# Two-stage mixture-of-experts image block with self-correlation, layer norms and 3x3 convolution

A Trainium2 kernel in raw Bass, and a series of changes to it. Each change is traced through the code, then its result is given.

The kernel keeps eight images as 128 partitions by 2304 columns, works on six chunks of 384 columns, and gives each engine its own ordered list of steps. For each chunk PE and ACT form the amplified channels `amp`, DVE multiplies them by shifted copies, and PE reduces the products in PSUM, from where ACT copies them to `yraw`. The L1 factors go through `rl1` and the two slots of `rl1sq`, are split into a high and a low row in `rl1rows`, and PE spreads them over the partitions with `half_sel`. DVE scales `yraw` by them before `fc`, and layer norms, a routed mixture, a convolution and a second gated mixture follow. All order between engines comes from hand-written semaphore counts, and the eight PSUM banks are shared out between the steps through tables such as `LN_BANK` and `FC_BANK`.

## The inputs

The reference program's inputs, by name, type and shape:

~~~text
x: float32 [8, 64, 24, 24]
L0_conv_w11: float32 [32, 64]
L0_conv_g1: float32 [32]
L0_conv_b1: float32 [32]
L0_conv_m1: float32 [32]
L0_conv_v1: float32 [32]
L0_conv_w12: float32 [64, 496]
L0_conv_g2: float32 [64]
L0_conv_b2: float32 [64]
L0_conv_m2: float32 [64]
L0_conv_v2: float32 [64]
L0_conv_wfc: float32 [64, 128]
L0_conv_bfc: float32 [64]
L0_ffn_Wr: float32 [64, 8]
L0_ffn_br: float32 [8]
L0_ffn_W1: float32 [8, 64, 128]
L0_ffn_b1: float32 [8, 128]
L0_ffn_W2: float32 [8, 128, 64]
L0_ffn_b2: float32 [8, 64]
L0_ffn_gamma: float32 [64]
L0_ffn_beta: float32 [64]
L1_conv_w: float32 [64, 64, 3, 3]
L1_ffn_Wg: float32 [64, 8]
L1_ffn_bg: float32 [8]
L1_ffn_W1: float32 [8, 64, 256]
L1_ffn_b1: float32 [8, 256]
L1_ffn_W2: float32 [8, 256, 64]
L1_ffn_b2: float32 [8, 64]
~~~

## The kernel

This version passes the check below. Parts that the changes do not touch are left out, as marked.

~~~python
from contextlib import ExitStack
import numpy as np
import concourse.bass as bass
from concourse import mybir
BATCH, CH, HT, WD = 8, 64, 24, 24
PIX = HT * WD
MID = 32
EXP = 8
F0 = 128
F1 = 256
HID = F1 // 128
PAIRS = BATCH // 2
COLS = PAIRS * PIX
BANK = 384
TILE = 128
NT = COLS // TILE
NCH = COLS // BANK
CT = BANK // TILE
GROUPS = 2
GCH = NCH // GROUPS
GCOLS = COLS // GROUPS
GTILES = NT // GROUPS
GN = 2 * GTILES
PIECES = 4
PIECE = BANK // PIECES
STATS = 3
STAT = BANK // STATS
HALFPIX = PIX // 2
ROWS = HT // 2
GT = 4
TAPS = 9
PADW = WD + 2
PADN = (HT + 2) * PADW
CAPACITY = -(-BATCH * PIX * 5 // (4 * EXP))
UNITS = EXP * HID
TEAM = 2
TEAMS = EXP // TEAM
BLOCKS = F1 // 64
# ... lines 39 to 41 left out
ALU = mybir.AluOpType
ACT = mybir.ActivationFunctionType
AX = mybir.AxisListType.X
EARLY = {
# ... lines 46 to 53 left out
LATE = {
# ... lines 55 to 57 left out
def places(table):
    out, at = {}, 0
    for name, n in table.items():
        out[name] = (at, at + n)
        at += n
    return out, at
def chunk(c):
    return slice(c * BANK, (c + 1) * BANK)
def tiles(c):
    return range(CT * c, CT * (c + 1))
def chunks_for(p):
    return -(-(p + 1) * PIX // BANK)
def chunks_under(q):
    return -(-(SPANS[q][0] + SPANS[q][1]) // BANK)
def images_for(c):
    return -(-(c + 1) * BANK // PIX)
def images_in(c):
    return c * BANK // PIX
def pieces(c):
    out, a = [], c * BANK
    while a < (c + 1) * BANK:
        p, y0 = a // PIX, a % PIX // WD
        ny = min(HT - y0, ((c + 1) * BANK - a) // WD)
        out.append((p, y0, ny))
        a += ny * WD
    return out
RT_SUM, RT_L1, RT_SOFT1, RT_PICKED, RT_L2, RT_IDX, RT_DIFF, RT_WD, RT_WB, RT_WDT, RT_B2 = 1, 3, 5, 11, 12, 13, 15, 21, 22, 23, 24
GT_LOGITS, GT_APART, GT_ALL = 1, 9, 18
GATE_PIECES = 4
FAR = 3e38
SPANS = [(0, 512), (512, 512), (1024, 512), (1536, 512), (2048, 256)]
STEPS = len(SPANS) * TEAMS * BLOCKS
RING = 2
HELD = 4
BOTH_FROM = 7
GATE_LOADS = [[(0, 2), (2, 4), (4, 8)]] + [[(0, 8)]] * (len(SPANS) - 1)
LN_BANK = [[6, 7, 5, 0, 1, 6], [7, 6, 7, 6, 7, 5]]
BATCHES = [[[0], [1, 2], [3, 4, 5]], [[0, 1, 2], [3, 4], [5]]] + [[[0, 1, 2], [3, 4, 5]]] * 3
ROWS_AT = [0, 3, 6, 6, 6]
SUMS_BANK = [[6, 7, 0], [7, 6, 5]]
AMP_BANK = [2, 3]
Y_BANK = [4, 0]
FC_BANK = [5, 1]
SLOTS = 8
TURNED_BANK = [5, 7]
GROUP_BANK = [0, 6]
CONV_PAIR = [1, 2, 3, 3]
LOGIT_BANK = [5, 6]
TURN_BANK = [6, 7]
def batch_of(i, c):
    return next(b for b, cs in enumerate(BATCHES[i]) if c in cs)
ROOTED = [(0, 0), (0, 1), (0, 2), (1, 0), (1, 1), (1, 2), (2, 1), (3, 0), (3, 1), (4, 0)]
def rooted_by(i, b):
    return len([k for k in range(b + 1) if (i, k) in ROOTED])
def sums_bank(i, b):
    return SUMS_BANK[i][b] if i < 2 else ln_bank(i, BATCHES[i][b][1])
def same_bank(i, c):
    return max([k for k in range(c) if ln_bank(i, k) == ln_bank(i, c)], default=None)
def ln_bank(i, c):
    if (i, c) == (3, 2):
        return GROUP_BANK[1]
    return LN_BANK[i][c] if i < 2 else GROUP_BANK[c // GCH] + (c % GCH + i) % 2
def second_mixture():
    at = [(q, g, b) for q in range(len(SPANS)) for g in range(TEAMS) for b in range(BLOCKS)]
    out = [("hidden", *at[n]) for n in range(2)]
    for n in range(0, STEPS, 2):
        out += [("hidden", *at[k]) for k in range(n + 2, min(n + 4, STEPS))] + [("down", *at[k]) for k in (n, n + 1)]
    return out
ORDER = {
# ... lines 127 to 143 left out
        l1 0, l1 1, products 0 3, amplify 3, products 1 3, fc 0, fc 1, amplify 4, l1 2, l1 3, products 2 3, amplify 5, products 3 3, fc 2, fc 3, moments 1 0,
        moments 1 1, moments 1 2, l1 4, l1 5, root 1 0, products 4 3, products 5 3, fc 4, fc 5, moments 1 3, moments 1 4, moments 1 5, root 1 1, root 1 2,
        router, select 0, hidden0 0, select_scaled 0, hidden0 1, hidden0 2, hidden0 3, select 1, hidden0 4, select_scaled 1, hidden0 5, hidden0 6, hidden0 7,
        hidden0 8, hidden0 9, moments 2 0, moments 2 1, moments 2 2, hidden0 10, hidden0 11, hidden0 12, hidden0 13, hidden0 14, hidden0 15, table 0,
        moments 3 0, square 3 1, square 3 2, copy 3 1, copy 3 2, moments 2 3, root 3 0, moments 2 4, moments 2 5, root 2 1, moments 4 0, square 3 3,
        moments 4 1, square 4 2, copy 4 2, copy 3 3, root 4 0, moments 3 4, moments 3 5, root 3 1, table 1, mix 3, gate 0 2, mix 7, moments 4 3, moments 4 4,
        moments 4 5, mix 10, gate 1 2, mix 60,
    """,
    "DVE": """
        root 0 0, constants, spread 0 0, root 0 1, spread 0 1, spread 0 2, l1 0, root 0 2, shifted 0, shifted 1, shifted 2, shifted 3, spread 0 3, spread 0 4,
        l1 1, shifted 4, shifted 5, spread 0 5, shifted 6, shifted 7, l1_split 0, shifted 8, shifted 9, l1_split 1, spread_l1 0, l1 2, shifted 10, shifted 11, shifted 12, shifted 13,
        shifted 14, shifted 15, shifted 16, shifted 17, shifted 18, shifted 19, shifted 20, l1 3, shifted 21, shifted 22, shifted 23, spread_l1 1, shifted 24,
        shifted 25, fc 0, l1_split 2, fc 1, l1_split 3, l1 4, shifted 26, shifted 27, shifted 28, shifted 29, shifted 30, shifted 31, shifted 32, spread_l1 2, spread_l1 3, shifted 33,
        shifted 34, shifted 35, shifted 36, shifted 37, fc 2, shifted 38, shifted 39, shifted 40, l1 5, shifted 41, shifted 42, shifted 43, shifted 44, l1_split 4,
        shifted 45, shifted 46, l1_split 5, shifted 47, root 1 0, fc 3, spread_l1 4, spread 1 0, spread_l1 5, spread 1 1, spread 1 2, fc 4, fc 5, center_w2, root 1 1, root 1 2,
        spread 1 3, spread 1 4, spread 1 5, router, down0 0 1, down0 1 1, root 2 0, spread 2 0, spread 2 1, spread 2 2, down0 2 1, down0 3 1, root 3 0, spread 3 0, spread 3 1, spread 3 2, root 2 1, conv 0, spread 2 3,
        spread 2 4, conv 1, spread 2 5, root 4 0, spread 4 0, spread 4 1, spread 4 2, root 3 1, gate 0 0, gate 0 1, gate 0 2, gate 0 3, turn_all 0,
        spread 3 3, spread 3 4, spread 3 5, conv 2, mix 1, conv 3, mix 1, root 4 1, mix 1, spread 4 3, spread 4 4, spread 4 5, mix 1, gate 1 0, gate 1 1,
        gate 1 2, gate 1 3, mix 1, turn_all 1, mix 15,
    """,
}
def order(engine):
    mix = iter([step for step in second_mixture()
                if engine == "PE" or (engine == "ACT" and step[0] == "hidden")
                or (engine == "DVE" and step[0] == "down" and step[3] == BLOCKS - 1)])
    out = []
    for entry in ORDER[engine].split(","):
        name, *at = entry.split() or [""]
        at = [int(a) for a in at]
        if name == "mix":
            out += [next(mix) for _ in range(at[0])]
        elif name:
            out.append((name, *at))
    return out
def build(nc, x, early_in, mix0_in, late_in, gates_hbm, out):
# ... lines 179 to 182 left out
    with ctx:
        def sb(name, shape, dt=F32):
            return ctx.enter_context(nc.sbuf_tensor(name, shape, dt))
        def sem(name):
            return ctx.enter_context(nc.semaphore(name))
# ... lines 188 to 190 left out
        def E(name, rows=128):
            return early[0:rows, at_e[name][0]:at_e[name][1]]
        def M(name, rows=128):
            return mix0[0:rows, at_m[name][0]:at_m[name][1]]
        def L(name, rows=128):
            return late[0:rows, at_l[name][0]:at_l[name][1]]
        X = sb("X", [128, COLS])
        D = sb("D", [128, COLS])
        Q = sb("Q", [128, COLS])
        N = sb("N", [128, COLS])
# ... lines 201 to 206 left out
        fill = sb("fill", [128, 128])
        eps = sb("eps", [128, 2])
        bnw = sb("bnw", [128, 8])
        unread = sb("unread", [128, 1])
        amp = sb("amp", [128, NCH, 2, BANK])
        amp_flat = amp[:, :, :, :].rearrange("p c h n -> p (c h n)")
        moved = sb("moved", [128, SLOTS, 2, BANK])
        rl1 = sb("rl1", [32 * PIECES, PIECE])
        rl1sq = sb("rl1sq", [32 * PIECES, 2, PIECE])
        rl1high = sb("rl1high", [32 * PIECES, PIECE], F32R)
        rl1rows = sb("rl1rows", [32 * PIECES, 2, PIECE], F32R)
        half_sel = sb("half_sel", [32 * PIECES, PIECES, 128], F32R)
        h1 = sb("h1", [128, 4, PIX])
        gram = h1[:, :, 0:BANK]
        yraw = sb("yraw", [128, COLS])
        w1sel = sb("w1sel", [128, PAIRS, 2, F0])
        h0 = amp_flat[:, 0:COLS].rearrange("p (s n) -> p s n", s=4)
        tmp = [D[:, 0:512], D[:, 512:1024]]
        w2sum = sb("w2sum", [128, EXP + 1])
        imsum = sb("imsum", [128, 2, PAIRS])
        msum = sb("msum", [128, 2, BATCH])
# ... lines 228 to 250 left out
        PS = ctx.enter_context(nc.psum_tensor("PS", [128, 8, 512], F32))
        def pair(k, n=BANK, lo=0, hi=128):
            return PS[lo:hi, 2 * k:2 * k + 2, 0:n]
        def psum(bank):
            return PS[:, bank, 0:BANK]
        def cols(t, c):
            return t[:, chunk(c)]
        def icols(t, p, lo=0, hi=128):
            return t[lo:hi, p * PIX:(p + 1) * PIX].rearrange("p (j n) -> p j n", j=2)
        def two(t):
            return t.rearrange("p (j n) -> p j n", j=2)
# ... lines 262 to 267 left out
        root = sem("root")
        rows_zero, sel_zero, sel_done = sem("rows_zero"), sem("sel_zero"), sem("sel_done")
        LN = [{k: sem(f"ln{i}_{k}") for k in
               ("centered", "squared", "copied", "summed", "rooted", "inverted", "spread", "normed")}
              for i in range(5)]
        amp_mm, amp_done = sem("amp_mm"), sem("amp_done")
        moved_in = [sem(f"moved_in{i}") for i in range(SLOTS)]
        moved_sw = [sem(f"moved_sw{i}") for i in range(SLOTS)]
        l1_mm, l1_max, l1_inv, l1_sq, l1_bc = sem("l1_mm"), sem("l1_max"), sem("l1_inv"), sem("l1_sq"), sem("l1_bc")
        l1_high, l1_rows, half_done = sem("l1_high"), sem("l1_rows"), sem("half_done")
        turned_mm, gram_done, y_mm, y_copied = sem("turned_mm"), sem("gram_done"), sem("y_mm"), sem("y_copied")
        y_scaled, y_act, fc_mm, x1_done = sem("y_scaled"), sem("y_act"), sem("fc_mm"), sem("x1_done")
        rt, rt_pe, rt_act = sem("rt"), sem("rt_pe"), sem("rt_act")
        w2_less = sem("w2_less")
        sel_w1, sel_w1p, sel_w2, sel_b1 = sem("sel_w1"), sem("sel_w1p"), sem("sel_w2"), sem("sel_b1")
        sel_w2p, sel_b1p = sem("sel_w2p"), sem("sel_b1p")
        f0_mm, f0_act, f0_out, f0_res = sem("f0_mm"), sem("f0_act"), sem("f0_out"), sem("f0_res")
        x2_done = sem("x2_done")
        img0 = sem("img0")
# ... lines 287 to 294 left out
        def down_bank(m):
            return 6 if m >= BOTH_FROM and m % 2 else 4
        def ring(n):
            return (n + 1) % RING
        def hid(n, half):
            return h2[n // 2 % 2][:, 2 * (n % 2) + half, :]
        def hidden0_pair(n):
            return (0, 1, 3)[n % 3] if n < 8 else (1, 3)[n % 2]
        ov = out.rearrange("(h p) c y z -> h c p (y z)", h=2)
        xv = x.rearrange("(h p) c y z -> p h c (y z)", h=2)
        def landed_by(n):
            return 32 * ((n // GT + 1) // 2)
# ... lines 307 to 330 left out
            def gates_to_hbm(g):
                sp.wait_ge(gT_done, 3 * (g + 1))
                dst = gates_hbm[:, GCOLS * g:GCOLS * (g + 1)].rearrange("e (q k n) -> k e q n", q=3, k=3)
                for k in range(3):
                    sp.dma_start(dst[k], gT[32 * k:32 * k + 2 * EXP]).then_inc(gates_out[g], 16)
                sp.wait_ge(gates_out[g], 48)
            def gates_over_channels(q):
                a, n = SPANS[q]
                for k, (e0, e1) in enumerate(GATE_LOADS[q]):
                    for half in range(2):
                        src = gates_hbm[EXP * half + e0:EXP * half + e1, a:a + n].unsqueeze(0).to_broadcast([64, e1 - e0, n])
                        sp.dma_start(gB[q % 2][64 * half:64 * half + 64, e0:e1, 0:n], src).then_inc(gB_in[q][k], 16)
# ... lines 343 to 366 left out
        def _(pe):
# ... lines 368 to 402 left out
            def unread(n):
                bank, read, count = spare[-1]
                pe.wait_ge(filled, 1)
                pe.wait_ge(read, count)
                for _ in range(n):
                    pe.matmul(PS[:, bank, BANK:BANK + 128], fill[:, :], fill[:, :], start=len(spare) == 1, stop=True, skip_group_check=True)
            def warm(n):
                pe.wait_ge(filled, 1)
                pe.wait_ge(first_ld, 16)
                pe.wait_ge(amp_done, 2 * NCH)
                for _ in range(n):
                    pe.matmul(PS[:, AMP_BANK[1], 0:256], fill[:, :], early[:, 0:256], start=True, stop=True, skip_group_check=True)
            def root_(i, b):
# ... lines 416 to 424 left out
                for k in range(STATS):
                    for j, c in enumerate(cs):
                        a = c * BANK + k * STAT
                        mm = pe.matmul(PS[32 * j:32 * j + 32, bank, BANK:BANK + STAT], mean[:, k], Q[:, a:a + STAT],
                                       start=k == 0, stop=k == STATS - 1, skip_group_check=True)
                mm.then_inc(LN[i]["summed"], 1)
            def spread(i, c):
                b = batch_of(i, c)
                cs = BATCHES[i][b]
                if (i, c) == (0, 0):
                    pe.wait_ge(rows_zero, 1)
                    pe.wait_ge(sel_done, GCH)
                pe.wait_ge(LN[i]["inverted"], b + 1)
                if i != 2:
                    pe.wait_ge(LN[i]["copied"], cs[-1] + 1)
                if (i, c) == (2, GCH):
                    pe.wait_ge(LN[3]["normed"], GCH)
                if i == 3 and c >= GCH:
                    pe.wait_ge(gT_done, 3)
                k = same_bank(i, c)
                if k in cs:
                    pe.wait_ge(LN[i]["normed"], k + 1)
                for k in range(STATS):
                    mm = pe.matmul(PS[:, ln_bank(i, c), k * STAT:(k + 1) * STAT], stat_sel[:, cs.index(c), k],
                                   rows[:, ROWS_AT[i] + b, :], start=True, stop=True, skip_group_check=True)
                mm.then_inc(LN[i]["spread"], 1)
            def amplify(c):
                pe.wait_ge(rows_ld, 16)
                pe.wait_ge(LN[0]["normed"], c + 1)
                if c > 0:
                    pe.wait_ge(amp_done, 2 * c)
                    pe.wait_ge(l1_max, c)
                for half in range(2):
                    q = slice(64 * half, 64 * half + 64)
                    pe.matmul(psum(AMP_BANK[half]), E("w11")[q], N[q, chunk(c)], start=True, stop=True).then_inc(amp_mm, 1)
            def l1(c):
                pe.wait_ge(early_ld, 16)
                pe.wait_ge(amp_done, 2 * c + 2)
                w = E("l1_sum").rearrange("p (k m) -> p k m", k=PIECES)
                for half in range(2):
                    for k in range(PIECES):
                        mm = pe.matmul(PS[32 * k:32 * k + 32, AMP_BANK[0], BANK:BANK + PIECE], w[:, half], amp[:, c, half, k * PIECE:(k + 1) * PIECE],
                                       start=half == 0, stop=half == 1, skip_group_check=True)
                mm.then_inc(l1_mm, 1)
                if c == NCH - 1:
                    spare.append((AMP_BANK[0], l1_max, NCH))
            def turned(t):
                pe.wait_ge(early_ld, 16)
                pe.wait_ge(amp_done, 2)
                pe.wait_ge(LN[0]["normed"], 3)
                w = E("turned").rearrange("p (t m) -> p t m", t=GT)[:, t]
                for half in range(2):
                    if t:
                        pe.wait_ge(gram_done, 2 * (t - 1) + half + 1)
                    pe.matmul(psum(TURNED_BANK[half]), w, amp[:, 0, half, :], start=True, stop=True).then_inc(turned_mm, 1)
            def products(c, t):
                pe.wait_ge(gram_done, 8 * c + 2 * t + 2)
                if t == 0 and c == 1:
                    pe.wait_ge(LN[0]["normed"], 4)
                elif t == 0 and c > 1:
                    pe.wait_ge(y_copied, c - 1)
                w = E("w12").rearrange("p (t o) -> p t o", t=GT)[:, t]
                for half in range(2):
                    mm = pe.matmul(PS[64 * half:64 * half + 64, Y_BANK[c % 2], 0:BANK], w, gram[:, 2 * (t % 2) + half, :],
                                   start=t == 0, stop=t == GT - 1, skip_group_check=True)
                mm.then_inc(y_mm, 1)
                if t == GT - 1 and Y_BANK[c % 2] == spare[-1][0]:
                    spare.append((4, y_copied, c + 1))
            def spread_l1(c):
                pe.wait_ge(l1_rows, c + 1)
                if c == 0:
                    pe.wait_ge(half_done, 1)
                    pe.wait_ge(gram_done, 2 * GT)
                if c < 2:
                    pe.wait_ge(LN[0]["normed"], (3, 5)[c])
                else:
                    pe.wait_ge(x1_done, c - 1)
                for k in range(PIECES):
                    mm = pe.matmul(PS[:, FC_BANK[c % 2], k * PIECE:(k + 1) * PIECE], half_sel[:, k], rl1rows[:, c % 2, :], start=True, stop=True,
                                   skip_group_check=True)
                mm.then_inc(l1_bc, 1)
            def fc(c):
                pe.wait_ge(y_act, c + 1)
                pe.matmul(psum(FC_BANK[c % 2]), E("wfcx"), N[:, chunk(c)], start=True, stop=False)
                pe.matmul(psum(FC_BANK[c % 2]), E("wfcy"), yraw[:, chunk(c)], start=False, stop=True).then_inc(fc_mm, 1)
            def route_logits():
                pe.wait_ge(mix0_ld, 16)
                pe.wait_ge(rt, RT_SUM)
                for a in range(2):
                    mm = pe.matmul(PS[0:8, 4, 0:8], msum[:, a, :], M("wr"), start=a == 0, stop=a == 1)
                mm.then_inc(rt_pe, 1)
            def route_loads():
                pe.wait_ge(rt, RT_SOFT1)
                pe.matmul(PS[0:8, 4, 8:16], M("ones8", 8)[:, 0:8], r8[:, 4, :], start=True, stop=True).then_inc(rt_pe, 1)
            def route_picks():
                pe.wait_ge(rt, RT_PICKED)
                pe.matmul(PS[:, 4, 16:32], M("ones8", 8), pickd[:, 0, :, :].rearrange("p b c -> p (b c)"),
                          start=True, stop=True).then_inc(rt_pe, 1)
            def weights():
                pe.wait_ge(rt, RT_WD)
                pe.matmul(PS[:, 5, 32:48], M("ones8", 8), pickd[:, 1, :, :].rearrange("p b c -> p (b c)"),
                          start=True, stop=True)
                pe.matmul(PS[0:8, 5, 0:8], r8[:, 14, :], M("eye8", 8), start=True, stop=True,
                          skip_group_check=True).then_inc(rt_pe, 1)
            def bias():
                pe.wait_ge(rt, RT_WDT)
                pe.wait_ge(w2_less, 4)
                for half in range(2):
                    mm = pe.matmul(PS[64 * half:64 * half + 64, 5, 16:16 + PAIRS], M("b2", 8), wdT[:, PAIRS * half:PAIRS * half + PAIRS],
                                   start=True, stop=True, skip_group_check=True)
                mm.then_inc(rt_pe, 1)
            def hidden0(n):
                p, k = n // 4, n // 2 % 2
# ... lines 538 to 573 left out
            def conv(p):
                pe.wait_ge(late_ld, 16)
                pe.wait_ge(LN[3]["normed"], chunks_for(p))
                if p == 0:
                    pe.wait_ge(f0_act, 4 * PAIRS)
                elif p == 1:
                    pe.wait_ge(f0_res, PAIRS)
                elif p == 2:
                    pe.wait_ge(LN[3]["normed"], NCH)
                else:
                    pe.wait_ge(x3_done, p)
                w = L("conv").rearrange("p (t o) -> p t o", t=TAPS)
                iv = img[:, p, :].rearrange("p (y z) -> p y z", z=PADW)
                for tap in range(TAPS):
                    dy, dx = tap // 3, tap % 3
                    for half in range(2):
                        q = slice(64 * half, 64 * half + 64)
                        for j in range(2):
                            o = 64 * (half ^ j)
                            mm = pe.matmul(PS[o:o + 64, 2 * CONV_PAIR[p] + j, 0:HALFPIX], w[q, tap, :],
                                           iv[q, j * ROWS + dy:j * ROWS + dy + ROWS, dx:dx + WD],
                                           start=tap == 0, stop=tap == TAPS - 1, skip_group_check=True)
                mm.then_inc(conv_mm, 1)
                if CONV_PAIR[p] == 2:
                    spare.append((4, x3_done, p + 1))
            def logits(g, k):
                pe.wait_ge(late_ld, 16)
                pe.wait_ge(x3_done, PAIRS // GROUPS * (g + 1))
                pe.wait_ge(LN[4]["normed"], GCH * (g + 1) if g else k + 1)
                for t in tiles(GCH * g + k):
                    n = 2 * (t - GTILES * g)
                    mm = pe.matmul(PS[:, LOGIT_BANK[g], EXP * n:EXP * (n + 2)], N[:, t * TILE:(t + 1) * TILE], L("wg"), start=True, stop=True)
                if k == GCH - 1:
                    mm.then_inc(lg_mm, 1)
            def turn_all(g):
                pe.wait_ge(gt, GT_ALL * (g + 1))
                if g == 0:
                    pe.wait_ge(LN[3]["copied"], NCH)
                else:
                    pe.wait_ge(LN[4]["normed"], NCH)
                for t in range(GTILES):
                    mm = pe.matmul(PS[32 * (t % 3):32 * (t % 3) + 32, TURN_BANK[g], t // 3 * TILE:(t // 3 + 1) * TILE],
                                   gw_flat[:, 2 * EXP * t:2 * EXP * (t + 2)], E("ident"), start=True, stop=True, skip_group_check=True)
                mm.then_inc(gT_mm, 3)
            def hidden(q, g, b):
                n = (TEAMS * q + g) * BLOCKS + b
                a, w = SPANS[q]
                pe.wait_ge(late_ld, 16)
                pe.wait_ge(LN[4]["normed"], chunks_under(q))
                if n < RING:
                    pe.wait_ge(x3_done, PAIRS // GROUPS)
                    if n == 1:
                        pe.wait_ge(LN[4]["normed"], GCH)
                else:
                    pe.wait_ge(f1_act, n - RING + 1)
# ... lines 629 to 666 left out
        def _(act):
            def load_table(function):
                act.activation(unread[:, :], eps[:, 0:1], function)
            def constants():
                for p in range(PAIRS):
                    act.dma_start(X[64:128, p * PIX:(p + 1) * PIX], xv[p, 1]).then_inc(x_in[p], 16)
                act.wait_ge(epsset, 1)
                load_table(ACT.Sqrt)
                act.wait_ge(first_ld, 16)
                act.activation(bnw[:, 0:1], E("bn1")[:, 3:4], ACT.Sqrt, bias=eps[:, 1:2]).then_inc(bn_a, 1)
                act.activation(bnw[:, 4:5], E("bn2")[:, 3:4], ACT.Sqrt, bias=eps[:, 1:2]).then_inc(bn_a, 1)
            def moments(i, c):
                if i == 2:
                    act.wait_ge(f0_res, images_for(c))
                    act.activation(cols(Q, c), cols(D, c), ACT.Square).then_inc(LN[2]["squared"], 1)
                    return
                square(i, c)
                copy(i, c)
            def square(i, c):
                act.wait_ge(LN[i]["centered"], c + 1)
                act.activation(cols(Q, c), psum(ln_bank(i, c)), ACT.Square).then_inc(LN[i]["squared"], 1)
            def copy(i, c):
                act.wait_ge(LN[i]["centered"], c + 1)
                act.activation(cols(D, c), psum(ln_bank(i, c)), ACT.Copy).then_inc(LN[i]["copied"], 1)
            def root_(i, b):
                n = 32 * len(BATCHES[i][b])
                e = 0 if i in (0, 3) else 1
                act.wait_ge(LN[i]["summed"], b + 1)
                act.activation(roots[0:n, ROWS_AT[i] + b, :], PS[0:n, sums_bank(i, b), BANK:BANK + STAT], ACT.Sqrt,
                               bias=eps[0:n, e:e + 1]).then_inc(LN[i]["rooted"], 1)
                if (i, b) == (1, 2):
                    load_table(ACT.Exp)
            def table(function):
                load_table((ACT.Sqrt, ACT.Gelu)[function])
            def amplify(c):
                act.wait_ge(fold, 2)
                for half in range(2):
                    act.wait_ge(amp_mm, 2 * c + half + 1)
                    act.activation(amp[:, c, half, :], psum(AMP_BANK[half]), ACT.Relu, bias=bnw[:, 3:4],
                                   scale=bnw[:, 2:3]).then_inc(amp_done, 1)
            def l1(c):
                act.wait_ge(l1_inv, c + 1)
                act.activation(rl1sq[:, c % 2, :], rl1sq[:, c % 2, :], ACT.Square).then_inc(l1_sq, 1)
                act.wait_ge(l1_sq, c + 1)
                if c > 0:
                    act.wait_ge(l1_rows, c)
                act.activation(rl1high[:, :], rl1sq[:, c % 2, :], ACT.Copy, scale=E("stat_low")).then_inc(l1_high, 1)
            def products(c, t):
                if t == GT - 1:
                    act.wait_ge(y_mm, GT * (c + 1))
                    act.activation(cols(yraw, c), psum(Y_BANK[c % 2]), ACT.Copy).then_inc(y_copied, 1)
            def fc(c):
                act.wait_ge(y_scaled, c + 1)
                act.activation(cols(yraw, c), cols(yraw, c), ACT.Relu, bias=bnw[:, 7:8], scale=bnw[:, 6:7]).then_inc(y_act, 1)
            def router():
                act.wait_ge(rt, RT_L1)
                act.activation(r8[:, 3, :], r8[:, 0, :], ACT.Exp, bias=r8[:, 1, 0:1], accum_out=r8[:, 2, 0:1]).then_inc(rt_act, 1)
                act.wait_ge(rt, RT_L2)
                act.activation(r8[:, 7, :], r8[:, 6, :], ACT.Exp, accum_out=r8[:, 2, 1:2]).then_inc(rt_act, 1)
                load_table(ACT.Gelu)
                act.wait_ge(rt, RT_DIFF)
                act.activation(r8[:, 12, 1:2], r8[:, 12, 0:1], ACT.Tanh, scale=0.5).then_inc(rt_act, 1)
            def select(p):
                act.wait_ge(rt, RT_IDX)
                act.wait_ge(w2_less, 4)
                w2b1 = M("w2b1").rearrange("p (e n) -> p e n", e=EXP)
                for half in range(2):
                    b = PAIRS * half + p
                    for k in range(2):
                        n = 2 * (2 * p + half) + k
                        e = act.value_load(picki[0:1, 2 * b + k:2 * b + k + 1], min_val=0, max_val=EXP - 1)
                        act.activation(w2b1sel[:, n, :], w2b1[:, bass.ds(e, 1), :], ACT.Copy).then_inc(sel_b1, 1)
            def select_scaled(p):
                for half in range(2):
# ... lines 741 to 747 left out
            def hidden0(n):
                p, k, half = n // 4, n // 2 % 2, n % 2
                act.wait_ge(f0_mm, n + 1)
                act.wait_ge((sel_b1, sel_b1p)[p // 2], 2 * (2 * (p % 2) + half) + k + 1)
                if n >= 4:
                    act.wait_ge(f0_out, 2 * (p - 1) + k + 1)
                act.activation(two(h0[:, 2 * k + half, :]), pair(hidden0_pair(n), HALFPIX), ACT.Gelu,
                               bias=w2b1sel[:, 2 * (2 * p + half) + k, CH:CH + 1]).then_inc(f0_act, 1)
            def gate(g, k):
                if k == 2:
                    act.wait_ge(gt, GT_ALL * g + GT_APART)
                    act.activation(apart[:, 1, :], apart[:, 0, :], ACT.Tanh, scale=0.5).then_inc(gt_act, 1)
# ... lines 760 to 781 left out
        def _(pool):
            pool.dma_start(X[0:64, 0:PIX], xv[0, 0]).then_inc(first_x, 16)
            pool.memset(stat_sel[:, :, :, :].bitcast(F32), 0.0).then_inc(sel_zero, 1)
            pool.memset(img[:, :, :].rearrange("p b n -> p (b n)"), 0.0).then_inc(img0, 1)
            pool.wait_ge(sel_zero, 1)
            pool.wait_ge(img0, 1)
            pool.wait_ge(rows_ld, 16)
            for j in range(GCH):
                one = slice(32 * j, 32 * j + 32)
                pool.tensor_copy(stat_sel[one, j], E("stat_rows")[one].rearrange("p (k m) -> p k m", k=STATS)).then_inc(sel_done, 1)
            pool.wait_ge(sel_done, GCH)
            pool.wait_ge(early_ld, 16)
            pool.tensor_copy(half_sel[:, :, :], E("half_rows").rearrange("p (k m) -> p k m", k=PIECES)).then_inc(half_done, 1)
            for c in range(1, NCH):
                for t in range(GT):
                    behind = GT * c + t - 2
                    if behind >= GT:
                        pool.wait_ge(moved_in[behind % SLOTS], landed_by(behind))
                    if (c, t) == (1, GT - 1):
                        pool.wait_ge(still, 1)
                    shift_group(pool, moved_sw, c, t, (2, 3))
            pool.wait_ge(img0, 1)
            pool.wait_ge(mix0_ld, 16)
            pool.wait_ge(rt, RT_IDX)
            for p in range(PAIRS):
                b = PAIRS + p
                w1 = M("w1").rearrange("p (e f) -> p e f", e=EXP)
                for k in range(2):
                    e = pool.value_load(picki[0:1, 2 * b + k:2 * b + k + 1], min_val=0, max_val=EXP - 1)
                    pool.tensor_copy(w1sel[64:128, p, k, :], w1[64:128, bass.ds(e, 1), :]).then_inc(sel_w1p, 1)
            pool.wait_ge(sel_w1p, 2 * PAIRS)
            pool.wait_ge(w2_less, 4)
            w2b1 = M("w2b1").rearrange("p (e n) -> p e n", e=EXP)
            for p in range(PAIRS // 2, PAIRS):
                for half in range(2):
                    b = PAIRS * half + p
                    for k in range(2):
                        n = 2 * (2 * (p - PAIRS // 2) + half) + k
                        e = pool.value_load(picki[0:1, 2 * b + k:2 * b + k + 1], min_val=0, max_val=EXP - 1)
                        pool.tensor_copy(w2b1sel[:, 2 * PAIRS + n, :], w2b1[:, bass.ds(e, 1), :]).then_inc(sel_b1p, 1)
                        pool.wait_ge(sel_b1p, n + 1)
                        pool.wait_ge(rt, RT_WB)
# ... lines 824 to 826 left out
        def _(ve):
# ... lines 828 to 835 left out
            def then(ins, s=rt):
                ins.then_inc(s, 1)
                step[s.name] = step.get(s.name, 0) + 1
                ve.wait_ge(s, step[s.name])
# ... lines 840 to 874 left out
            def high_and_low(i, b, n, y):
                then(ve.tensor_scalar(high[0:n], y, E("stat_low")[0:n], None, ALU.mult), root)
                ve.tensor_tensor(rows[0:n, ROWS_AT[i] + b, :], y, high[0:n].bitcast(F32), ALU.subtract).then_inc(LN[i]["inverted"], 1)
            def spread(i, c):
# ... lines 879 to 888 left out
                if i == 1:
                    for p, y0, ny in pieces(c):
                        a, n = p * PIX + y0 * WD, ny * WD
                        k = 0 if y0 == 0 else 1
                        last = ve.scalar_tensor_tensor(out=N[:, a:a + n], in0=PS[:, ln_bank(1, c), a - c * BANK:a - c * BANK + n], scalar=1.0,
                                                       in1=D[:, a:a + n], op0=ALU.mult, op1=ALU.mult, accum_out=imsum[:, k, p:p + 1])
                    last.then_inc(LN[1]["normed"], 1)
                elif i == 3:
                    ve.wait_ge(img0, 1)
                    for p, y0, ny in pieces(c):
                        a, n = p * PIX + y0 * WD, ny * WD
                        iv = img[:, p, :].rearrange("p (y z) -> p y z", z=PADW)
                        last = ve.tensor_tensor(iv[:, 1 + y0:1 + y0 + ny, 1:1 + WD],
                                                PS[:, ln_bank(3, c), a - c * BANK:a - c * BANK + n].rearrange("p (y z) -> p y z", z=WD),
                                                D[:, a:a + n].rearrange("p (y z) -> p y z", z=WD), ALU.mult)
                    last.then_inc(LN[3]["normed"], 1)
                else:
                    ve.tensor_tensor(cols(N, c), psum(ln_bank(i, c)), cols(D, c), ALU.mult).then_inc(LN[i]["normed"], 1)
            def l1(c):
                ve.wait_ge(l1_mm, c + 1)
                if c > 0:
                    ve.wait_ge(l1_inv, c)
                if c > 1:
                    ve.wait_ge(l1_bc, c - 1)
                ve.tensor_scalar(rl1[:, :], PS[0:32 * PIECES, AMP_BANK[0], BANK:BANK + PIECE], 1e-12, None, ALU.max).then_inc(l1_max, 1)
                ve.wait_ge(l1_max, c + 1)
                q = rl1sq[:, c % 2, :]
                ve.reciprocal(q, rl1[:, :]).then_inc(l1_inv, 1)
            def l1_split(c):
                ve.wait_ge(l1_high, c + 1)
                if c > 1:
                    ve.wait_ge(l1_bc, c - 1)
                ve.tensor_tensor(rl1rows[:, c % 2, :], rl1sq[:, c % 2, :], rl1high[:, :].bitcast(F32), ALU.subtract).then_inc(l1_rows, 1)
            def shifted(n):
                c, t, half = n // 8, n // 2 % 4, n % 2
                k = GT * c + t
                ve.wait_ge(amp_done, 2 * c + 2)
                if c == 0:
                    ve.wait_ge(turned_mm, n + 1)
                    src = psum(TURNED_BANK[half])
                else:
                    ve.wait_ge(moved_in[k % SLOTS], landed_by(k))
                    ve.wait_ge(moved_sw[k % SLOTS], landed_by(k))
                    src = moved[:, k % SLOTS, half, :]
                if n >= 4:
                    ve.wait_ge(y_mm, n // 2 - 1)
                ve.tensor_tensor(gram[:, 2 * (t % 2) + half, :], src, amp[:, c, half, :],
                                 ALU.mult).then_inc(gram_done, 1)
            def spread_l1(c):
                ve.wait_ge(y_copied, c + 1)
                ve.wait_ge(l1_bc, c + 1)
                ve.tensor_tensor(cols(yraw, c), psum(FC_BANK[c % 2]), cols(yraw, c), ALU.mult).then_inc(y_scaled, 1)
            def fc(c):
                ve.wait_ge(fc_mm, c + 1)
                ve.scalar_tensor_tensor(out=cols(X, c), in0=psum(FC_BANK[c % 2]), scalar=E("bfc"), in1=cols(X, c),
                                        op0=ALU.add, op1=ALU.add).then_inc(x1_done, 1)
            def center_w2():
                ve.wait_ge(mix0_ld, 16)
                w2b1 = M("w2b1").rearrange("p (e n) -> p e n", e=EXP)
                ve.tensor_reduce(w2sum[:, 0:EXP], w2b1[:, :, 0:CH], AX, ALU.add).then_inc(w2_less, 1)
                ve.tensor_reduce(w2sum[0:8, EXP:EXP + 1], M("b2", 8), AX, ALU.add).then_inc(w2_less, 1)
                ve.wait_ge(w2_less, 2)
                ve.scalar_tensor_tensor(out=w2b1[:, :, 0:CH], in0=w2sum[:, 0:EXP].unsqueeze(2).to_broadcast([128, EXP, CH]), scalar=-1.0 / CH,
                                        in1=w2b1[:, :, 0:CH], op0=ALU.mult, op1=ALU.add).then_inc(w2_less, 1)
                ve.scalar_tensor_tensor(out=M("b2", 8), in0=w2sum[0:8, EXP:EXP + 1].to_broadcast([8, CH]), scalar=-1.0 / CH,
                                        in1=M("b2", 8), op0=ALU.mult, op1=ALU.add).then_inc(w2_less, 1)
            def router():
                ve.wait_ge(mix0_ld, 16)
                ve.wait_ge(LN[1]["normed"], NCH)
                each = [128, 2, 2, PAIRS]
                then(ve.tensor_tensor(msum[:, :, :].rearrange("p a (h b) -> p a h b", h=2), imsum[:, :, :].unsqueeze(2).to_broadcast(each),
# ... lines 960 to 1015 left out
            def pick_w1(b, k):
                w1 = M("w1").rearrange("p (e f) -> p e f", e=EXP)
                ve.wait_ge(mix0_ld, 16)
                e = ve.value_load(picki[0:1, 2 * b + k:2 * b + k + 1], min_val=0, max_val=EXP - 1)
                ve.tensor_copy(w1sel[0:64, b, k, :], w1[0:64, bass.ds(e, 1), :]).then_inc(sel_w1, 1)
            def down0(p, k):
                if k == 1:
                    ve.wait_ge(f0_out, 2 * p + 2)
                    ve.scalar_tensor_tensor(out=icols(D, p), in0=pair(2, HALFPIX), scalar=b2sel[:, p:p + 1],
                                            in1=icols(N, p), op0=ALU.add, op1=ALU.add).then_inc(f0_res, 1)
# ... lines 1026 to 1072 left out
            def turn_all(g):
                if g:
                    ve.wait_ge(gates_out[0], 48)
                ve.wait_ge(gT_mm, 3 * (g + 1))
                ve.tensor_copy(gT[:, :, :], PS[0:96, TURN_BANK[g], 0:3 * TILE].rearrange("p (q n) -> p q n", q=3)).then_inc(gT_done, 3)
            def down(q, g, b):
# ... lines 1079 to 1088 left out
                for r in range(TEAM):
                    e = TEAM * g + r
                    ve.scalar_tensor_tensor(out=tmp[r][:, 0:w], in0=PS[:, down_bank(m) + r, 0:w], scalar=L("b2")[:, e:e + 1],
                                            in1=gB[q % 2][:, e, 0:w], op0=ALU.add, op1=ALU.mult).then_inc(o_mul, 1)
                for r in range(TEAM):
                    ve.wait_ge(o_mul, TEAM * m + r + 1)
                    if r:
                        ve.wait_ge(o_add, TEAM * m + r)
                    ve.tensor_tensor(X[:, a:a + w], tmp[r][:, 0:w], X[:, a:a + w], ALU.add).then_inc(o_add, 1)
            part = {"constants": constants, "root": root_, "spread": spread,
                    "l1": l1, "l1_split": l1_split, "shifted": shifted, "spread_l1": spread_l1, "fc": fc,
                    "center_w2": center_w2, "router": router, "down0": down0, "conv": conv, "gate": gate, "turn_all": turn_all, "down": down}
            for name, *at in order("DVE"):
                if name in part:
                    part[name](*at)
def halves(a):
    return np.concatenate([a, a], axis=0)
def column(v):
    return np.reshape(v, (-1, 1))
def blockdiag(a):
    out = np.zeros((128, 128), np.float32)
    out[0:64, 0:64] = a
    out[64:128, 64:128] = a
    return out
def pack(table, parts):
    at, n = places(table)
    out = np.zeros((128, n), np.float32)
    for name, (a, b) in at.items():
        part = np.asarray(parts[name])
        part = part.reshape(part.shape[0], -1)
        out[0:part.shape[0], a:b] = part
    return out
def shift_of(t, s):
    return GT * t + s + 1
# ... lines 1123 to 1134 left out
def packed(v):
    piece_mean = np.zeros((2, 64, STATS, 2, 16), np.float32)
    stat_rows = np.zeros((4, 2, 16, STATS, 2, 64), np.float32)
    for k in range(STATS):
        for half in range(2):
            piece_mean[half, :, k, :, 2 * k + half] = 1 / CH
            stat_rows[:, :, 2 * k + half, k, half, :] = 1
    l1_sum = np.zeros((128, PIECES, 32), np.float32)
    half_rows = np.zeros((4, 32, PIECES, 2, 64), np.float32)
    for k in range(PIECES):
        l1_sum[:, k, k] = l1_sum[:, k, 16 + k] = MID / 128
        for half in range(2):
            half_rows[k, half, k, half, :] = half_rows[k, 16 + half, k, half, :] = 1
    turned = np.zeros((128, GT, 4, MID), np.float32)
    for t in range(GT):
        for s in range(4):
            for i in range(MID):
                turned[shift_of(t, s) + i, t, s, i] = 1
    wg = np.zeros((2, 64, 2, EXP), np.float32)
    wg[0, :, 0] = wg[1, :, 1] = v["L1_ffn_Wg"]
    diag = np.zeros((8, BATCH, 2), np.float32)
    diag[np.arange(8), np.arange(8)] = 1
# ... lines 1157 to 1198 left out
def kernel(**inputs):
# ... lines 1200 to 1205 left out
    aps = [nc.dram_tensor(name, a.shape, F32, kind="ExternalInput").ap() for name, a in arrays.items()]
    out = nc.dram_tensor("out", (BATCH, CH, HT, WD), F32, kind="ExternalOutput").ap()
    gates_hbm = nc.dram_tensor("gates_hbm", (2 * EXP, COLS), F32, kind="Internal").ap()
# ... lines 1209 to 1211 left out
~~~

## The check

Each version is built for the chip and then run in the instruction-level simulator with its race detector on. The run must end, and the outputs must be finite and agree with the reference within bounds. A version can fail by a data race (a PSUM bank conflict among them), a semaphore race, a deadlock, NaN or inf, wrong values, a read of memory that it has not written, or a refusal by the build. The simulator fills memory that was never written with NaN and refuses most reads of bytes that still belong to an earlier tile.

## Change 1, to the kernel above

~~~diff
--- before.py
+++ after.py
@@ -150,12 +150,12 @@
         moments 4 5, mix 10, gate 1 2, mix 60,
     """,
     "DVE": """
-        root 0 0, constants, spread 0 0, root 0 1, spread 0 1, spread 0 2, l1 0, root 0 2, shifted 0, shifted 1, shifted 2, shifted 3, spread 0 3, spread 0 4,
-        l1 1, shifted 4, shifted 5, spread 0 5, shifted 6, shifted 7, l1_split 0, shifted 8, shifted 9, l1_split 1, spread_l1 0, l1 2, shifted 10, shifted 11, shifted 12, shifted 13,
-        shifted 14, shifted 15, shifted 16, shifted 17, shifted 18, shifted 19, shifted 20, l1 3, shifted 21, shifted 22, shifted 23, spread_l1 1, shifted 24,
-        shifted 25, fc 0, l1_split 2, fc 1, l1_split 3, l1 4, shifted 26, shifted 27, shifted 28, shifted 29, shifted 30, shifted 31, shifted 32, spread_l1 2, spread_l1 3, shifted 33,
-        shifted 34, shifted 35, shifted 36, shifted 37, fc 2, shifted 38, shifted 39, shifted 40, l1 5, shifted 41, shifted 42, shifted 43, shifted 44, l1_split 4,
-        shifted 45, shifted 46, l1_split 5, shifted 47, root 1 0, fc 3, spread_l1 4, spread 1 0, spread_l1 5, spread 1 1, spread 1 2, fc 4, fc 5, center_w2, root 1 1, root 1 2,
+        root 0 0, constants, spread 0 0, root 0 1, spread 0 1, spread 0 2, l1 0, root 0 2, shifted 0, shifted 1, shifted 2, shifted 3, l1_split 0, spread 0 3, spread 0 4,
+        l1 1, shifted 4, shifted 5, spread 0 5, shifted 6, l1_split 1, shifted 7, shifted 8, shifted 9, spread_l1 0, l1 2, shifted 10, shifted 11, shifted 12, l1_split 2, shifted 13,
+        shifted 14, shifted 15, shifted 16, shifted 17, shifted 18, shifted 19, shifted 20, l1 3, shifted 21, shifted 22, l1_split 3, shifted 23, spread_l1 1, shifted 24,
+        shifted 25, fc 0, fc 1, l1 4, shifted 26, shifted 27, shifted 28, l1_split 4, shifted 29, shifted 30, shifted 31, shifted 32, spread_l1 2, spread_l1 3, shifted 33,
+        shifted 34, shifted 35, shifted 36, shifted 37, fc 2, shifted 38, shifted 39, shifted 40, l1 5, shifted 41, shifted 42, l1_split 5, shifted 43, shifted 44,
+        shifted 45, shifted 46, shifted 47, root 1 0, fc 3, spread_l1 4, spread 1 0, spread_l1 5, spread 1 1, spread 1 2, fc 4, fc 5, center_w2, root 1 1, root 1 2,
         spread 1 3, spread 1 4, spread 1 5, router, down0 0 1, down0 1 1, root 2 0, spread 2 0, spread 2 1, spread 2 2, down0 2 1, down0 3 1, root 3 0, spread 3 0, spread 3 1, spread 3 2, root 2 1, conv 0, spread 2 3,
         spread 2 4, conv 1, spread 2 5, root 4 0, spread 4 0, spread 4 1, spread 4 2, root 3 1, gate 0 0, gate 0 1, gate 0 2, gate 0 3, turn_all 0,
         spread 3 3, spread 3 4, spread 3 5, conv 2, mix 1, conv 3, mix 1, root 4 1, mix 1, spread 4 3, spread 4 4, spread 4 5, mix 1, gate 1 0, gate 1 1,
@@ -789,7 +789,6 @@
             for j in range(GCH):
                 one = slice(32 * j, 32 * j + 32)
                 pool.tensor_copy(stat_sel[one, j], E("stat_rows")[one].rearrange("p (k m) -> p k m", k=STATS)).then_inc(sel_done, 1)
-            pool.wait_ge(sel_done, GCH)
             pool.wait_ge(early_ld, 16)
             pool.tensor_copy(half_sel[:, :, :], E("half_rows").rearrange("p (k m) -> p k m", k=PIECES)).then_inc(half_done, 1)
             for c in range(1, NCH):
~~~

The change moves all `l1_split` entries earlier in the DVE list, moves `l1_split 2` and `l1_split 3` well forward, and drops the Pool's wait on `sel_done` before it fills `half_sel`. Two things are to be checked: whether ACT can signal each `l1_high` count without work queued behind the waiting `l1_split`, and whether `stat_sel` is complete before PE reads it.

`l1_split(0)` waits for `l1_high` at 1 from ACT's `l1(0)`. From `l1 0` onward the only `amplify` entries of the ACT list are `amplify 3`, `4` and `5`, so `amplify 2` comes earlier. PE's `amplify(2)` waits for `l1_max` at 2, and `l1 1` now stands behind `l1_split 0`. That is a deadlock, but one that shows only once every engine has stopped.

PE's `spread(0, 0)` keeps `pe.wait_ge(sel_done, GCH)`. Three copies add one each and `GCH` is 3, so PE reads a complete `stat_sel`.

On the Pool, the `stat_sel` copy for j = 1 reads partitions 32 to 63 of `early`, and the `half_sel` copy reads all 128. The Q7 cores share out an instruction's partitions 16 at a time from its first, so 32 to 47 fall to core 0, then to core 2. The Trainium skill's GPSIMD page says that consecutive Pool instructions are no barrier between cores. Only `early_ld` now stands between, so two cores can read one partition block at once, unordered, which the race detector refuses even for two reads. The copy needs only memsets and loads, so this race is met first.

Verdict: it fails with a data race.

Result: the version failed with a data race.

~~~text
RaceCondition: Serialization hazard (Pool instruction with Q7 core 0 reading SBUF partitions 32-47 then Pool instruction with Q7 core 2 reading SBUF partitions 32-47): the earlier instruction is Pool instruction #9 and engine Pool is only synchronized with Pool instructions through #7 when the current instruction issues; two Q7 cores both reading, or both writing, the same 16 SBUF partitions at the same time can corrupt data and hang the Pool engine (seen on trn2 hardware). Make the Pool engine wait for the earlier instruction's completion before it issues the current one.
Earlier instruction:
I-2995 :  PL TensorCopy out=[dt.float32r@stat_sel_set+37248:[[1152, 32], [1, 384]]] in=[dt.float32@early_set+81450:[[2538, 32], [1, 384]]]  update:S[sel_done]++1
Current instruction:
[cut]
~~~

## Change 2, to the kernel above

~~~diff
--- before.py
+++ after.py
@@ -150,12 +150,12 @@
         moments 4 5, mix 10, gate 1 2, mix 60,
     """,
     "DVE": """
-        root 0 0, constants, spread 0 0, root 0 1, spread 0 1, spread 0 2, l1 0, root 0 2, shifted 0, shifted 1, shifted 2, shifted 3, spread 0 3, spread 0 4,
-        l1 1, shifted 4, shifted 5, spread 0 5, shifted 6, shifted 7, l1_split 0, shifted 8, shifted 9, l1_split 1, spread_l1 0, l1 2, shifted 10, shifted 11, shifted 12, shifted 13,
-        shifted 14, shifted 15, shifted 16, shifted 17, shifted 18, shifted 19, shifted 20, l1 3, shifted 21, shifted 22, shifted 23, spread_l1 1, shifted 24,
-        shifted 25, fc 0, l1_split 2, fc 1, l1_split 3, l1 4, shifted 26, shifted 27, shifted 28, shifted 29, shifted 30, shifted 31, shifted 32, spread_l1 2, spread_l1 3, shifted 33,
-        shifted 34, shifted 35, shifted 36, shifted 37, fc 2, shifted 38, shifted 39, shifted 40, l1 5, shifted 41, shifted 42, shifted 43, shifted 44, l1_split 4,
-        shifted 45, shifted 46, l1_split 5, shifted 47, root 1 0, fc 3, spread_l1 4, spread 1 0, spread_l1 5, spread 1 1, spread 1 2, fc 4, fc 5, center_w2, root 1 1, root 1 2,
+        root 0 0, constants, spread 0 0, root 0 1, spread 0 1, spread 0 2, l1 0, root 0 2, shifted 0, shifted 1, shifted 2, shifted 3, l1_split 0, spread 0 3, spread 0 4,
+        l1 1, shifted 4, shifted 5, spread 0 5, shifted 6, l1_split 1, shifted 7, shifted 8, shifted 9, spread_l1 0, l1 2, shifted 10, shifted 11, shifted 12, l1_split 2, shifted 13,
+        shifted 14, shifted 15, shifted 16, shifted 17, shifted 18, shifted 19, shifted 20, l1 3, shifted 21, shifted 22, l1_split 3, shifted 23, spread_l1 1, shifted 24,
+        shifted 25, fc 0, fc 1, l1 4, shifted 26, shifted 27, shifted 28, l1_split 4, shifted 29, shifted 30, shifted 31, shifted 32, spread_l1 2, spread_l1 3, shifted 33,
+        shifted 34, shifted 35, shifted 36, shifted 37, fc 2, shifted 38, shifted 39, shifted 40, l1 5, shifted 41, shifted 42, l1_split 5, shifted 43, shifted 44,
+        shifted 45, shifted 46, shifted 47, root 1 0, fc 3, spread_l1 4, spread 1 0, spread_l1 5, spread 1 1, spread 1 2, fc 4, fc 5, center_w2, root 1 1, root 1 2,
         spread 1 3, spread 1 4, spread 1 5, router, down0 0 1, down0 1 1, root 2 0, spread 2 0, spread 2 1, spread 2 2, down0 2 1, down0 3 1, root 3 0, spread 3 0, spread 3 1, spread 3 2, root 2 1, conv 0, spread 2 3,
         spread 2 4, conv 1, spread 2 5, root 4 0, spread 4 0, spread 4 1, spread 4 2, root 3 1, gate 0 0, gate 0 1, gate 0 2, gate 0 3, turn_all 0,
         spread 3 3, spread 3 4, spread 3 5, conv 2, mix 1, conv 3, mix 1, root 4 1, mix 1, spread 4 3, spread 4 4, spread 4 5, mix 1, gate 1 0, gate 1 1,
~~~

The change only reorders the DVE list, placing each `l1_split` among earlier `shifted` steps, with `l1_split 0` now ahead of `l1 1`. Two things are to be checked: whether ACT reaches `l1(0)` without needing the `l1_max` count that `l1(1)` gives, and whether `l1_high` reaches 3 for `l1_split(2)` without the `y_scaled` count that `spread_l1(1)` gives.

From `l1 0` to its end the only `amplify` entries of the ACT list are `amplify 3`, `amplify 4` and `amplify 5`, so ACT must pass `amplify 2` before `l1 0`. ACT's `amplify(2)` waits for `amp_mm` at 2 * 2 + 1 = 5. PE's `amplify(2)`, which gives that count, first waits for `l1_max` at c = 2.

DVE's `l1(0)` has given 1, and the second increment is that of `l1(1)`. In the new list `l1 1` stands behind `l1_split 0`, which waits for `l1_high` at 1, and the first increment of `l1_high` is that of ACT's `l1(0)`. ACT therefore holds at `amp_mm` 4, PE at `l1_max` 1 and DVE at `l1_high` 0. Each waits for the next, so none moves again.

For the second place, the ACT list reads `fc 0, fc 1, amplify 4, l1 2`. `fc(1)` waits for `y_scaled` at 2, given by DVE's `spread_l1(1)`, which now follows `l1_split 2`. `l1_split(2)` needs `l1_high` at 3 from `l1 2`, a second circle. DVE stops earlier, at `l1_split 0`, so the first circle decides.

Verdict: it deadlocks.

Result: the version deadlocked.

~~~text
DeadlockException: Deadlock detected!
simulate(): machine quiescent with 19 timeline(s) still parked — deadlock:
  Core 0: ACT waits for PE, PE waits for DVE, DVE waits for ACT.
  Core 0: ACT is stuck at I-2249 (Activation, kernel.py:705): amp_mm (Sem160) is 4 and must be >= 5. PE I-346 (Matmult, kernel.py:459) would add 1, but PE is stuck at it; 7 more instructions would add to it.
  Core 0: PE is stuck at I-346 (Matmult, kernel.py:459): l1_max (Sem179) is 1 and must be >= 2. DVE I-3489 (TensorScalarPtr, kernel.py:913) would add 1, but comes 6 instructions a
~~~

## Change 3, to the kernel above

~~~diff
--- before.py
+++ after.py
@@ -151,11 +151,11 @@
     """,
     "DVE": """
         root 0 0, constants, spread 0 0, root 0 1, spread 0 1, spread 0 2, l1 0, root 0 2, shifted 0, shifted 1, shifted 2, shifted 3, spread 0 3, spread 0 4,
-        l1 1, shifted 4, shifted 5, spread 0 5, shifted 6, shifted 7, l1_split 0, shifted 8, shifted 9, l1_split 1, spread_l1 0, l1 2, shifted 10, shifted 11, shifted 12, shifted 13,
+        l1 1, shifted 4, shifted 5, spread 0 5, shifted 6, shifted 7, shifted 8, shifted 9, spread_l1 0, l1 2, shifted 10, shifted 11, shifted 12, shifted 13,
         shifted 14, shifted 15, shifted 16, shifted 17, shifted 18, shifted 19, shifted 20, l1 3, shifted 21, shifted 22, shifted 23, spread_l1 1, shifted 24,
-        shifted 25, fc 0, l1_split 2, fc 1, l1_split 3, l1 4, shifted 26, shifted 27, shifted 28, shifted 29, shifted 30, shifted 31, shifted 32, spread_l1 2, spread_l1 3, shifted 33,
-        shifted 34, shifted 35, shifted 36, shifted 37, fc 2, shifted 38, shifted 39, shifted 40, l1 5, shifted 41, shifted 42, shifted 43, shifted 44, l1_split 4,
-        shifted 45, shifted 46, l1_split 5, shifted 47, root 1 0, fc 3, spread_l1 4, spread 1 0, spread_l1 5, spread 1 1, spread 1 2, fc 4, fc 5, center_w2, root 1 1, root 1 2,
+        shifted 25, fc 0, fc 1, l1 4, shifted 26, shifted 27, shifted 28, shifted 29, shifted 30, shifted 31, shifted 32, spread_l1 2, spread_l1 3, shifted 33,
+        shifted 34, shifted 35, shifted 36, shifted 37, fc 2, shifted 38, shifted 39, shifted 40, l1 5, shifted 41, shifted 42, shifted 43, shifted 44,
+        shifted 45, shifted 46, shifted 47, root 1 0, fc 3, spread_l1 4, spread 1 0, spread_l1 5, spread 1 1, spread 1 2, fc 4, fc 5, center_w2, root 1 1, root 1 2,
         spread 1 3, spread 1 4, spread 1 5, router, down0 0 1, down0 1 1, root 2 0, spread 2 0, spread 2 1, spread 2 2, down0 2 1, down0 3 1, root 3 0, spread 3 0, spread 3 1, spread 3 2, root 2 1, conv 0, spread 2 3,
         spread 2 4, conv 1, spread 2 5, root 4 0, spread 4 0, spread 4 1, spread 4 2, root 3 1, gate 0 0, gate 0 1, gate 0 2, gate 0 3, turn_all 0,
         spread 3 3, spread 3 4, spread 3 5, conv 2, mix 1, conv 3, mix 1, root 4 1, mix 1, spread 4 3, spread 4 4, spread 4 5, mix 1, gate 1 0, gate 1 1,
@@ -213,9 +213,6 @@
         moved = sb("moved", [128, SLOTS, 2, BANK])
         rl1 = sb("rl1", [32 * PIECES, PIECE])
         rl1sq = sb("rl1sq", [32 * PIECES, 2, PIECE])
-        rl1high = sb("rl1high", [32 * PIECES, PIECE], F32R)
-        rl1rows = sb("rl1rows", [32 * PIECES, 2, PIECE], F32R)
-        half_sel = sb("half_sel", [32 * PIECES, PIECES, 128], F32R)
         h1 = sb("h1", [128, 4, PIX])
         gram = h1[:, :, 0:BANK]
         yraw = sb("yraw", [128, COLS])
@@ -491,16 +488,16 @@
                 if t == GT - 1 and Y_BANK[c % 2] == spare[-1][0]:
                     spare.append((4, y_copied, c + 1))
             def spread_l1(c):
-                pe.wait_ge(l1_rows, c + 1)
+                pe.wait_ge(l1_sq, c + 1)
                 if c == 0:
-                    pe.wait_ge(half_done, 1)
                     pe.wait_ge(gram_done, 2 * GT)
                 if c < 2:
                     pe.wait_ge(LN[0]["normed"], (3, 5)[c])
                 else:
                     pe.wait_ge(x1_done, c - 1)
+                sel = E("half_rows").rearrange("p (k m) -> p k m", k=PIECES)
                 for k in range(PIECES):
-                    mm = pe.matmul(PS[:, FC_BANK[c % 2], k * PIECE:(k + 1) * PIECE], half_sel[:, k], rl1rows[:, c % 2, :], start=True, stop=True,
+                    mm = pe.matmul(PS[:, FC_BANK[c % 2], k * PIECE:(k + 1) * PIECE], sel[:, k], rl1sq[:, c % 2, :], start=True, stop=True,
                                    skip_group_check=True)
                 mm.then_inc(l1_bc, 1)
             def fc(c):
@@ -707,10 +704,6 @@
             def l1(c):
                 act.wait_ge(l1_inv, c + 1)
                 act.activation(rl1sq[:, c % 2, :], rl1sq[:, c % 2, :], ACT.Square).then_inc(l1_sq, 1)
-                act.wait_ge(l1_sq, c + 1)
-                if c > 0:
-                    act.wait_ge(l1_rows, c)
-                act.activation(rl1high[:, :], rl1sq[:, c % 2, :], ACT.Copy, scale=E("stat_low")).then_inc(l1_high, 1)
             def products(c, t):
                 if t == GT - 1:
                     act.wait_ge(y_mm, GT * (c + 1))
@@ -789,9 +782,6 @@
             for j in range(GCH):
                 one = slice(32 * j, 32 * j + 32)
                 pool.tensor_copy(stat_sel[one, j], E("stat_rows")[one].rearrange("p (k m) -> p k m", k=STATS)).then_inc(sel_done, 1)
-            pool.wait_ge(sel_done, GCH)
-            pool.wait_ge(early_ld, 16)
-            pool.tensor_copy(half_sel[:, :, :], E("half_rows").rearrange("p (k m) -> p k m", k=PIECES)).then_inc(half_done, 1)
             for c in range(1, NCH):
                 for t in range(GT):
                     behind = GT * c + t - 2
@@ -914,11 +904,6 @@
                 ve.wait_ge(l1_max, c + 1)
                 q = rl1sq[:, c % 2, :]
                 ve.reciprocal(q, rl1[:, :]).then_inc(l1_inv, 1)
-            def l1_split(c):
-                ve.wait_ge(l1_high, c + 1)
-                if c > 1:
-                    ve.wait_ge(l1_bc, c - 1)
-                ve.tensor_tensor(rl1rows[:, c % 2, :], rl1sq[:, c % 2, :], rl1high[:, :].bitcast(F32), ALU.subtract).then_inc(l1_rows, 1)
             def shifted(n):
                 c, t, half = n // 8, n // 2 % 4, n % 2
                 k = GT * c + t
@@ -1096,7 +1081,7 @@
                         ve.wait_ge(o_add, TEAM * m + r)
                     ve.tensor_tensor(X[:, a:a + w], tmp[r][:, 0:w], X[:, a:a + w], ALU.add).then_inc(o_add, 1)
             part = {"constants": constants, "root": root_, "spread": spread,
-                    "l1": l1, "l1_split": l1_split, "shifted": shifted, "spread_l1": spread_l1, "fc": fc,
+                    "l1": l1, "shifted": shifted, "spread_l1": spread_l1, "fc": fc,
                     "center_w2": center_w2, "router": router, "down0": down0, "conv": conv, "gate": gate, "turn_all": turn_all, "down": down}
             for name, *at in order("DVE"):
                 if name in part:
@@ -1142,9 +1127,9 @@
     l1_sum = np.zeros((128, PIECES, 32), np.float32)
     half_rows = np.zeros((4, 32, PIECES, 2, 64), np.float32)
     for k in range(PIECES):
-        l1_sum[:, k, k] = l1_sum[:, k, 16 + k] = MID / 128
+        l1_sum[:, k, k] = MID / 128
         for half in range(2):
-            half_rows[k, half, k, half, :] = half_rows[k, 16 + half, k, half, :] = 1
+            half_rows[k, half, k, half, :] = 1
     turned = np.zeros((128, GT, 4, MID), np.float32)
     for t in range(GT):
         for s in range(4):
~~~

The change removes the high and low split of the L1 factors, so that `spread_l1` reads `rl1sq` through `half_rows` after a wait on `l1_sq`, with one packed row per half. Two things are to be checked: whether the rows set in `l1_sum` and `half_rows` deliver each factor exactly once, and whether `l1_sq` and `l1_bc` order every write of `rl1sq` against PE's reads.

`l1_sum` now has MID / 128 only in column k of each 32, so `w[:, half]` puts the sum of one half on partition 32k + half alone. `half_rows[k, half, k, half, :]` is 1 for that partition, so matmul k takes partition 32k to outputs 0 to 63 and 32k + 1 to outputs 64 to 127, each factor once. The other rows are written as 0, become 1e-12 under the maximum and 1e24 after reciprocal and square. These are finite and meet zeros in `half_rows`.

DVE's reciprocal fills slot c % 2, and ACT squares it after `l1_inv` at c + 1. PE reads it after `l1_sq` at c + 1. DVE's `l1(c + 2)` waits for `l1_bc` at c + 1, so it rewrites the slot only after PE's matmuls. `l1_sq` used to precede `l1_rows` for the same chunk, so PE's wait is met by a subset of the old steps, and no new circle arises.

Without `half_done`, the load of `half_rows` is still covered: `l1_sq` at 1 follows PE's `l1(0)`, which waits for `early_ld`.

Verdict: it passes the check.

Result: the version passed the check.
